# A change to a kernel

A Trainium2 kernel in raw Bass for eight cores. Each change is traced through the code before it is run; then its result is given, and at the end why.

## The inputs

The reference program's inputs, by name, type and shape, before any split over the cores:

~~~text
L0_attn_x: float32 [8, 2048, 1024]
L0_attn_time_decay: float32 [1024]
L0_attn_time_first: float32 [1024]
L0_attn_time_mix_k: float32 [1, 1, 1024]
L0_attn_time_mix_v: float32 [1, 1, 1024]
L0_attn_time_mix_r: float32 [1, 1, 1024]
L0_attn_W_k: float32 [1024, 1024]
L0_attn_W_v: float32 [1024, 1024]
L0_attn_W_r: float32 [1024, 1024]
L0_attn_W_o: float32 [1024, 1024]
L0_ffn_wqkv: float32 [2, 1024, 1536]
L0_ffn_q_scale: float32 [2, 64]
L0_ffn_k_scale: float32 [2, 64]
L0_ffn_wo: float32 [2, 512, 1024]
L0_ffn_ln_g: float32 [2, 1024]
L0_ffn_ln_b: float32 [2, 1024]
L0_ffn_w1: float32 [2, 1024, 5460]
L0_ffn_b1: float32 [2, 5460]
L0_ffn_w2: float32 [2, 2730, 1024]
L0_ffn_b2: float32 [2, 1024]
~~~

## The kernel

This version passes the check below. Parts that the changes do not touch are left out, as marked.

~~~python
import math
import numpy as np
from contextlib import ExitStack
import concourse.bass as bass
import concourse.mybir as mybir
from concourse.bass_utils import run_bass_kernel_spmd
F32 = mybir.dt.float32
BF16 = mybir.dt.bfloat16
AF = mybir.ActivationFunctionType
ALU = mybir.AluOpType
AX = mybir.AxisListType
T = 2048
D = 1024
CH = 8
# ... lines 15 to 22 left out
FT = 512
NF = T // FT
NT = T // 128
NPS = 4 * NF
# ... lines 27 to 74 left out
        self.sem = sem
# ... lines 76 to 78 left out
    def tick(self, *name):
        self.n += 1
        if name:
            self.table[name] = self.n
        return 1
    def at(self, *name):
        return self.table.get(name, 1) if self.dry else self.table[name]
# ... lines 86 to 92 left out
def build(nc):
    dt = lambda nm, shp, k=None: (nc.dram_tensor(nm, shp, F32, kind=k)
                                  if k else nc.dram_tensor(nm, shp, F32)).ap()
# ... lines 96 to 111 left out
    x1_h = nc.dram_tensor("x1", [T, D], BF16).ap()
    ya_h = dt("ya", [T + 1, D])
# ... lines 114 to 116 left out
    with es:
        sem = lambda nm: es.enter_context(nc.semaphore(nm))
        pe_done, dve_done, act_done, pool_done = (
            Done(sem("pe_done")), Done(sem("dve_done")),
            Done(sem("act_done")), Done(sem("pool_done")))
        ENGINES = (pe_done, dve_done, act_done, pool_done)
        smw_in, cbf_in, zero_out = sem("smw_in"), sem("cbf_in"), sem("zero_out")
        wk_in, wv_in, wr_in = ([sem(f"{nm}{h}_in") for h in range(2)]
                               for nm in ("wk", "wv", "wr"))
        wo_in = sem("wo_in")
# ... lines 127 to 134 stand in the diff
        yr_in = [[sem(f"yr{l}{k}_in") for k in range(3)] for l in range(2)]
        ya_out = [[sem(f"ya{l}{k}_out") for k in range(3)] for l in range(2)]
# ... lines 137 to 143 left out
        yf_out = [[sem(f"yf{l}{k}_out") for k in range(3)] for l in range(2)]
        x1_in = [sem(f"x1_{k}_in") for k in range(2)]
# ... lines 146 to 156 left out
        fsb = lambda nm, shp, dty: front.enter_context(
            nc.sbuf_tensor(nm, shp, dty))
        WK = fsb("WK", [128, CH, D], BF16)
        WV = fsb("WV", [128, CH, D], BF16)
        WR = fsb("WR", [128, CH, D], BF16)
        WO = fsb("WO", [128, CH, D], BF16)
        XA = fsb("XA", [128, 2, D], F32)
        XB = fsb("XB", [128, 2, D], F32)
# ... lines 165 to 176 left out
        SG = fsb("SG", [128, 2, 2, FT], BF16)
        RG = fsb("RG", [128, 2, 2, FT], BF16)
        VT = fsb("VT", [128, 2, 2, FT], BF16)
        BB = fsb("BB", [128, 2, FT + 2], BF16)
        AA = fsb("AA", [128, 2, FT + 2], BF16)
        UN = fsb("UN", [128, 2, FT], BF16)
        QD = fsb("QD", [128, 2, FT], F32)
        RQ = fsb("RQ", [128, 2, FT], BF16)
        Z = fsb("Z", [128, 2, D], F32)
        X1T = fsb("X1T", [128, 2, D], BF16)
        CPP = fsb("CPP", [128, CH], F32)
        CBB = fsb("CBB", [128, CH], BF16)
        CAA = fsb("CAA", [128, CH], BF16)
        NU = fsb("NU", [128, CH], F32)
        TM = fsb("TM", [128, 3, CH], F32)
# ... lines 192 to 199 stand in the diff
        PO = front.enter_context(nc.psum_tensor("po", [128, 1024], F32))
# ... lines 201 to 206 stand in the diff
                self.WQKV = asb("WQKV", [128, CH, 1536], BF16)
                asb("W1HOLE", [128, 32768], BF16)
# ... lines 209 to 211 left out
                self.QZ = asb("QZ", [128, 2, 4, 3, 128], BF16)
# ... lines 213 to 231 left out
                self.PS = pa.enter_context(
                    nc.psum_tensor(f"psa_l{l}", [128, 4096], F32))
                pa.close()
            def bank(self, b):
                return self.PS[:, 512 * b:512 * b + 512]
# ... lines 237 to 243 left out
            def qkv(self, n, i):
                return self.bank(i if n == 0 else 3 + i)
# ... lines 246 to 252 stand in the diff
                return self.bank(6).bitcast(BF16)
            def o(self):
                return self.bank(7)
        class Ffn:
            def __init__(self, l):
# ... lines 258 to 271 left out
                self.X1 = bsb("X1T", [128, 2, D], BF16)
                self.BS = bsb("BS", [128, 4, 12], F32)
                self.MV = bsb("MV", [128, 4, 4], F32)
                ps = lambda nm, w, dty: pb.enter_context(
                    nc.psum_tensor(f"{nm}_l{l}", [128, w], dty))
# ... lines 277 to 281 left out
        A, F = [], []
# ... lines 283 to 285 left out
        def xsrc(t):
            return (XB if t < 2 else Z if t in (4, 5) else XA)[:, t % 2, :]
        def xsem(t):
            if t < 2:
                return xb_in[t], 16
            if t in (4, 5):
                return xz_in[t % 2], 16
            return xa_in[t % 2], 16 * (t // 2 if t < 4 else t // 2 - 1)
        def kpair(ps, j):
# ... lines 295 to 301 stand in the diff
            return 5 * ps + j + 5
        def rot_r(ps, j):
# ... lines 304 to 307 left out
        for ps_ in range(NPS):
            for j_ in range(2):
                ROT[rot_v(ps_, j_)] = ("vt", ps_, j_)
                ROT[rot_r(ps_, j_)] = ("rg", ps_, j_)
# ... lines 312 to 333 left out
        def out_pe(pe, g):
            bb, tc = g // 4, g % 4
# ... lines 336 to 345 stand in the diff
                                  WKVR[:, bb % 2, kc, tc * 128:tc * 128 + 128],
                                  WO[:, kc, 512 * half:512 * half + 512],
                                  start=(kc == 0), stop=(kc == CH - 1))
                i.then_inc(pe_done.sem, pe_done.tick("o", g, half))
        def rwkv_pe(pe):
# ... lines 351 to 353 left out
            for ps in range(NPS + 5):
                b, p = ps // 4, ps % 4
                if ps < NPS:
                    if p == 0:
                        pe.wait_ge(dve_done.sem, dve_done.at("mix", 0, b))
                    if b == 0 and p % 2 == 0:
                        pe.wait_ge(wk_in[p // 2], 16)
                    if ps >= 2:
                        pe.wait_ge(dve_done.sem, dve_done.at("dd", ps - 2))
# ... lines 363 to 366 left out
                    if p == 0:
                        pe.wait_ge(dve_done.sem, dve_done.at("mix", 1, b))
                    if b == 0 and p % 2 == 0:
                        pe.wait_ge(wv_in[p // 2], 16)
                    for j in range(2):
                        rot_free_pe(pe, rot_v(ps, j))
                        gemm_pe(pe, rot(rot_v(ps, j)), WV, XV, 2 * p + j, "v", ps, j)
                    if p == 0:
                        pe.wait_ge(dve_done.sem, dve_done.at("mix", 2, b))
                    if b == 0 and p % 2 == 0:
                        pe.wait_ge(wr_in[p // 2], 16)
                    for j in range(2):
                        rot_free_pe(pe, rot_r(ps, j))
# ... lines 380 to 385 stand in the diff
            ch = []
# ... lines 387 to 393 left out
        def hq_pe(pe, l, n):
            R = A[l]
            pe.wait_ge(yt_in[l][n % 4], 32 * (n // 4 + 1))
            for c in range(CH):
                i = pe.transpose(R.hqt(n)[:, c * 128:c * 128 + 128],
                                 R.YT[:, n % 4, c * 128:c * 128 + 128], cbf("ident"))
            i.then_inc(pe_done.sem, pe_done.tick("ht", l, n))
# ... lines 401 to 404 left out
        def qkv_pe(pe, l, n, w):
            R = A[l]
            if w == 0:
                pe.wait_ge(dve_done.sem, dve_done.at("hq", l, n, 1))
                if n == 1 and l:
                    pe.wait_ge(act_done.sem, act_done.at("gelu", 0, NF - 1, NJ - 1))
                    pe.wait_ge(dve_done.sem, dve_done.at("ys", 0, NF - 1, 3, 1))
# ... lines 412 to 426 left out
        def score_pe(pe, l, n, hp):
# ... lines 428 to 430 left out
            if hp == 0:
                pe.wait_ge(act_done.sem, act_done.at("kr", l, n))
                pe.wait_ge(act_done.sem, act_done.at("qz", l, n))
# ... lines 434 to 437 left out
                else:
                    pe.wait_ge(dve_done.sem, dve_done.at("t2", l, 0, 1))
                    pe.wait_ge(act_done.sem, act_done.at("sq", l, 0, 0))
                    pe.wait_ge(pool_done.sem, pool_done.at("qz", l, 1))
# ... lines 442 to 497 left out
                    pe.wait_ge(dve_done.sem, dve_done.at("on", l, n - 1))
# ... lines 499 to 514 left out
            pe.wait_ge(dve_done.sem, dve_done.at("on", l, n))
# ... lines 516 to 529 left out
        def wo_pe(pe, l, n, half):
# ... lines 531 to 542 left out
                              R.WOF[:, kc, half * 512:half * 512 + 512],
                              start=(kc == 0), stop=(kc == 3))
# ... lines 545 to 564 stand in the diff
                  ).then_inc(pe_done.sem, pe_done.tick("qkt", l, 0))
            score_pe(pe, l, 0, 0)
# ... lines 567 to 628 left out
        def ffn_pe(pe, l):
            R = F[l]
            for fb in range(NF):
# ... lines 632 to 656 left out
                for tc in range(4):
# ... lines 658 to 682 left out
                    if tc in (0, 2) and fb + 1 < NF:
                        zt_pe(pe, l, fb + 1, tc // 2)
        def stats_v(v, BS, MV, srcs, *name):
            for h in range(2):
                if dve_done.n:
                    v.wait_ge(dve_done.sem, dve_done.n)
                v.bn_stats(BS[:, 6 * h:6 * h + 6], srcs[h]
                           ).then_inc(dve_done.sem, dve_done.tick())
            v.wait_ge(dve_done.sem, dve_done.n)
            v.bn_aggr(MV, BS[:]).then_inc(dve_done.sem, dve_done.tick(*name))
        def ln1_v(v, t):
            v.wait_ge(*xsem(t))
            stats_v(v, BS1, MV1[:, t, 0:2],
# ... lines 696 to 718 stand in the diff
                v.wait_ge(pool_done.sem, pool_done.at("hc", b))
                v.wait_ge(act_done.sem, act_done.at("sc", 2, b - 1))
# ... lines 721 to 725 left out
        def mix_v(v, m, b):
# ... lines 727 to 735 left out
            for q in range(2):
# ... lines 737 to 742 left out
                v.tensor_tensor(X[:, cs, :], X[:, cs, :], H[:, b % 2, cs, 2:FT + 2],
                                ALU.add
                                ).then_inc(dve_done.sem, dve_done.tick("mix", m, b))
        def decay_v(v, ps):
            p = ps % 4
            for j in range(2):
                oc = 2 * p + j
                v.wait_ge(pe_done.sem, pe_done.at("k", ps, j))
                if ps and j == 0:
                    v.wait_ge(pool_done.sem, pool_done.at("po", ps - 1))
                    v.wait_ge(dve_done.sem, dve_done.at("dd", ps - 1))
# ... lines 754 to 762 left out
            v.tensor_tensor(DD[:], PP[:, :, 0:FT],
                            PK[:, o:o + 1024].rearrange("p (j n) -> p j n", j=2),
                            ALU.subtract).then_inc(dve_done.sem, dve_done.tick("dd", ps))
            v.wait_ge(dve_done.sem, dve_done.at("dd", ps))
            if ps:
                v.wait_ge(dve_done.sem, dve_done.at("aa", ps - 1, 1))
# ... lines 769 to 779 left out
        def wkv_v(v, ps):
            b, p, k = ps // 4, ps % 4, ps % 2
            v.wait_ge(act_done.sem, act_done.at("rq", ps))
            v.wait_ge(dve_done.sem, dve_done.at("nm", ps))
            v.tensor_tensor(UN[:], UN[:], RQ[:], ALU.mult
                            ).then_inc(dve_done.sem, dve_done.tick("nq", ps))
            v.wait_ge(dve_done.sem, dve_done.at("nq", ps))
            v.wait_ge(act_done.sem, act_done.at("rg", ps, 1))
            if b >= 2:
                v.wait_ge(pe_done.sem, pe_done.at("o", 4 * (b - 2) + 3, 1))
            v.tensor_tensor(WKVR[:, b % 2, 2 * p:2 * p + 2, :], UN[:], RG[:, k], ALU.mult
                            ).then_inc(dve_done.sem, dve_done.tick("wk", ps))
        def state_v(v, ps):
# ... lines 793 to 803 left out
            if ps:
                v.wait_ge(dve_done.sem, dve_done.at("wk", ps - 1))
# ... lines 806 to 810 left out
            if ps:
                v.wait_ge(act_done.sem, act_done.at("rq", ps - 1))
# ... lines 813 to 818 left out
            for j in range(2):
                oc = 2 * p + j
                v.tensor_tensor_scan(AA[:, j, 2:FT + 2], E1[:, j, :], UN[:, j, :],
                                     CAA[:, oc:oc + 1], ALU.mult, ALU.add
                                     ).then_inc(dve_done.sem, dve_done.tick("aa", ps, j))
            v.wait_ge(pool_done.sem, pool_done.at("ai", ps))
            v.wait_ge(dve_done.sem, dve_done.at("aa", ps, 1))
# ... lines 826 to 831 left out
            v.tensor_tensor(UN[:], UN[:], VT[:, k], ALU.add
                            ).then_inc(dve_done.sem, dve_done.tick("nm", ps))
        def rwkv_v(v):
            v.wait_ge(smw_in, 16)
            v.tensor_scalar(NU[:], smw("u"), -1.0, None, ALU.mult
# ... lines 837 to 842 left out
                ln1_v(v, t)
            dx_v(v, 0)
# ... lines 845 to 851 stand in the diff
                    decay_v(v, ps)
                if 0 <= g < NT:
                    ln2_v(v, g)
                if 1 <= ps <= NPS:
                    wkv_v(v, ps - 1)
                if ps + 6 < NT:
                    ln1_v(v, ps + 6)
                last = p == 3 and ps + 1 < NPS
                if last:
                    dx_v(v, ps // 4 + 1)
                if 0 <= g < NT and not last:
                    z_v(v, g)
                if ps < NPS:
                    state_v(v, ps)
                if last:
                    mix_v(v, 0, ps // 4 + 1)
                    if 0 <= g < NT:
# ... lines 869 to 874 stand in the diff
            if n >= 2:
                v.wait_ge(pe_done.sem, pe_done.at("gv", l, n - 2))
            v.tensor_copy(R.HQ[:, n % 2, :, :],
                          R.hqt(n).rearrange("p (c n) -> p c n", c=8)
                          ).then_inc(dve_done.sem, dve_done.tick("hq", l, n, 1))
# ... lines 880 to 885 left out
        def rope_v(v, l, n, w):
# ... lines 887 to 893 left out
            if w == 0:
                if l and n == 0:
                    v.wait_ge(pe_done.sem, pe_done.at("w2", 0, NF - 1, 3, 1))
# ... lines 897 to 900 left out
            v.tensor_tensor(t1, qk, rt[:, 0, w].unsqueeze(1).to_broadcast([128, 8, 64]),
                            ALU.mult).then_inc(dve_done.sem, dve_done.tick())
            v.tensor_tensor(t2[:, :, 0:32], qk[:, :, 32:64],
                            rt[:, 1, w, 0:32].unsqueeze(1).to_broadcast([128, 8, 32]),
                            ALU.mult).then_inc(dve_done.sem, dve_done.tick())
            v.tensor_tensor(t2[:, :, 32:64], qk[:, :, 0:32],
                            rt[:, 1, w, 32:64].unsqueeze(1).to_broadcast([128, 8, 32]),
                            ALU.mult).then_inc(dve_done.sem, dve_done.tick("t2", l, n, w))
# ... lines 909 to 939 left out
        def on_v(v, l, n):
# ... lines 941 to 943 left out
                v.wait_ge(dve_done.sem, dve_done.at("on", l, n - 2))
# ... lines 945 to 948 left out
            v.tensor_tensor(R.OTK[:, n % 2, :].rearrange("p (h d) -> p h d", h=8),
                            R.o().rearrange("p (h d) -> p h d", h=8),
                            R.RC[:, n % 2, :].unsqueeze(2).to_broadcast([128, 8, 64]),
                            ALU.mult
                            ).then_inc(dve_done.sem, dve_done.tick("on", l, n))
        def ya_v(v, l, n, half):
# ... lines 955 to 959 left out
            v.tensor_tensor(yr, yr, R.wo(half), ALU.add
# ... lines 961 to 967 stand in the diff
                    rope_v(v, l, n, 1)
# ... lines 969 to 1045 left out
        def ffn_v(v, l):
            R = F[l]
            for fb in range(NF):
# ... lines 1049 to 1062 left out
                for tc in range(4):
                    n = 4 * fb + tc
                    for half in range(2):
                        v.wait_ge(pe_done.sem, pe_done.at("w2", l, fb, tc, half))
                        v.wait_ge(pool_done.sem, pool_done.at("yb2", l, n))
# ... lines 1068 to 1091 left out
        def rstd1_s(s, MV, ready, *name):
            s.wait_ge(dve_done.sem, ready)
            s.activation(MV[:, 2:3], MV[:, 1:2], AF.Ln, bias=smw("eps")
                         ).then_inc(act_done.sem, act_done.tick())
            s.wait_ge(act_done.sem, act_done.n)
            s.activation(MV[:, 2:3], MV[:, 2:3], AF.Exp, scale=-0.5
                         ).then_inc(act_done.sem, act_done.tick(*name))
        def h_s(s, t):
# ... lines 1100 to 1103 left out
            s.activation(HT[:, t % 2, :], xsrc(t), AF.Identity,
                         bias=MV1[:, t, 3:4], scale=MV1[:, t, 2:3]
                         ).then_inc(act_done.sem, act_done.tick("h", t))
        def ht_s(s, t):
            b, tc = t // 4, t % 4
            s.wait_ge(pe_done.sem, pe_done.at("tr", t))
            if b >= 2 and tc == 0:
                s.wait_ge(dve_done.sem, dve_done.at("mix", 2, b - 2))
# ... lines 1112 to 1115 left out
        def sc_s(s, m, b):
            X = (XK, XV, XR)[m]
            if b:
                s.wait_ge(pe_done.sem, pe_done.at("kvr"[m], 4 * b - 1, 1))
            for c in range(0 if b else CH // 2, CH):
                s.wait_ge(dve_done.sem, dve_done.at("dx", b, c // 4))
                s.activation(X[:, c, :], DX[:, c, :], AF.Copy, scale=TM[:, m, c:c + 1]
                             ).then_inc(act_done.sem, act_done.tick("sc", m, b))
        def vr_s(s, ps):
# ... lines 1125 to 1131 left out
            if ps >= 2:
                s.wait_ge(dve_done.sem, dve_done.at("wk", ps - 2))
            for j in range(2):
                s.wait_ge(pe_done.sem, pe_done.at("r", ps, j))
                s.activation(RG[:, k, j, :], rot(rot_r(ps, j)), AF.Sigmoid
                             ).then_inc(act_done.sem, act_done.tick("rg", ps, j))
        def sg_s(s, ps):
            p, k = ps % 4, ps % 2
            s.wait_ge(dve_done.sem, dve_done.at("dd", ps))
            for j in range(2):
                oc = 2 * p + j
                s.activation(SG[:, k, j, :], DD[:, j, :], AF.Sigmoid,
                             bias=NU[:, oc:oc + 1]
                             ).then_inc(act_done.sem, act_done.tick("sg", ps, j))
        def e_s(s, ps):
# ... lines 1147 to 1152 left out
            s.activation(E2[:], DP[:], AF.Exp, scale=-1.0
                         ).then_inc(act_done.sem, act_done.tick("e2", ps))
        def rq_s(s, ps):
            s.wait_ge(dve_done.sem, dve_done.at("qd", ps))
            s.activation(QD[:], QD[:], AF.Ln, bias=smw("one9")
# ... lines 1158 to 1161 left out
            s.activation(RQ[:], QD[:], AF.Exp, scale=-1.0
                         ).then_inc(act_done.sem, act_done.tick("rq", ps))
        def y0_s(s, g):
            s.wait_ge(dve_done.sem, dve_done.at("z", g, 1))
# ... lines 1166 to 1190 stand in the diff
            s.wait_ge(dve_done.sem, dve_done.at("tm"))
            for t in range(4):
# ... lines 1193 to 1196 left out
            sc_s(s, 0, 0)
            sc_s(s, 1, 0)
            h_s(s, 4)
# ... lines 1200 to 1206 stand in the diff
                if ps < NPS:
# ... lines 1208 to 1214 stand in the diff
                    sc_s(s, 0, ps // 4 + 1)
# ... lines 1216 to 1219 left out
                if 0 <= g < NT and not last:
                    y0_s(s, g)
# ... lines 1222 to 1231 stand in the diff
            if l and n == 0 and w == 0:
                s.wait_ge(pe_done.sem, pe_done.at("w2", 0, NF - 1, 3, 1))
            if n and w == 0:
                s.wait_ge(dve_done.sem, dve_done.at("sr", l, n - 1))
            s.activation(R.SQ[:, 512 * w:512 * w + 512], R.qkv(n, w), AF.Square
# ... lines 1237 to 1255 left out
        def qz_s(s, l, n):
            R = A[l]
            s.wait_ge(pe_done.sem, pe_done.at("qkt", l, n))
            for h in range(2):
                s.activation(R.QZ[64 * h:64 * h + 64, h, :, n % 3, :],
                             qk_src(l, n, 0)[64 * h:64 * h + 64], AF.Copy
                             ).then_inc(act_done.sem, act_done.tick("qz", l, n))
# ... lines 1263 to 1267 left out
        def ex_s(s, l, n, hp, h):
# ... lines 1269 to 1280 left out
            s.activation(R.PRB[:, u % 2, h, 0:nk], S[:, 640 * h:640 * h + nk],
                         AF.Exp, bias=R.MX[:, u % 2, h:h + 1],
                         accum_out=R.SM[:, n % 2, 2 * hp + h:2 * hp + h + 1]
# ... lines 1284 to 1341 left out
        def rstd_s(s, R, k, w, ready, *name):
            s.wait_ge(dve_done.sem, ready)
            s.wait_ge(act_done.sem, act_done.n)
            s.activation(R.MV[:, k:k + w, 2:3], R.MV[:, k:k + w, 1:2], AF.Ln,
                         bias=smw("eps")).then_inc(act_done.sem, act_done.tick())
            s.wait_ge(act_done.sem, act_done.n)
            s.activation(R.MV[:, k:k + w, 2:3], R.MV[:, k:k + w, 2:3], AF.Exp,
                         scale=-0.5).then_inc(act_done.sem, act_done.tick(*name))
        def hb_s(s, l, fb, p):
            R = F[l]
            for half in range(2):
                s.wait_ge(pe_done.sem, pe_done.at("zt", l, fb, p, half))
                for cc in range(4):
                    c = half * 4 + cc
                    s.activation(R.HB[:, c, p * 256:p * 256 + 256],
                                 tp(l, fb, p, half)[:, cc * 256:cc * 256 + 256],
                                 AF.Identity, scale=smw(f"lng{l}")[:, c:c + 1],
                                 bias=smw(f"lnb{l}")[:, c:c + 1]
                                 ).then_inc(act_done.sem,
                                            act_done.tick("hb", l, fb, p, half))
        def ffn_s(s, l):
            R = F[l]
            for fb in range(NF):
                for j in range(NJ):
# ... lines 1366 to 1372 left out
                    s.activation(R.GE[:, jp, :], R.BG[jp][:], AF.Gelu,
                                 bias=smw(f"b1i{l}")[:, 2 * j + 1:2 * j + 2]
# ... lines 1375 to 1379 left out
                for tc in range(4):
# ... lines 1381 to 1383 left out
                    if fb + 1 < NF:
# ... lines 1385 to 1388 left out
                        elif tc == 2:
                            hb_s(s, l, fb + 1, 1)
        def negmean_g(g, MV, ready, *name):
            g.wait_ge(act_done.sem, ready)
            g.tensor_scalar(MV[:, 3:4], MV[:, 0:1], MV[:, 2:3], -1.0, ALU.mult, ALU.mult
                            ).then_inc(pool_done.sem, pool_done.tick(*name))
# ... lines 1395 to 1408 stand in the diff
            if t >= 2:
                g.wait_ge(act_done.sem, act_done.at("h", t - 2))
            negmean_g(g, MV1[:, t, :], act_done.at("r1", t), "n1", t)
        def carry_g(g, ps):
            p = ps % 4
            cs = slice(2 * p, 2 * p + 2)
            if ps:
                g.wait_ge(dve_done.sem, dve_done.at("dd", ps - 1))
            g.tensor_copy(PP[:, :, 0:1], CPP[:, cs].unsqueeze(2)
                          ).then_inc(pool_done.sem, pool_done.tick("pi", ps))
            g.wait_ge(dve_done.sem, dve_done.at("pp", ps, 1))
            g.wait_ge(pool_done.sem, pool_done.at("pi", ps))
            g.tensor_copy(CPP[:, cs].unsqueeze(2), PP[:, :, FT:FT + 1]
                          ).then_inc(pool_done.sem, pool_done.tick("po", ps))
            if ps:
                g.wait_ge(dve_done.sem, dve_done.at("nm", ps - 1))
            g.tensor_copy(BB[:, :, 1:2], CBB[:, cs].unsqueeze(2)
                          ).then_inc(pool_done.sem, pool_done.tick("bi", ps))
            g.tensor_copy(AA[:, :, 1:2], CAA[:, cs].unsqueeze(2)
                          ).then_inc(pool_done.sem, pool_done.tick("ai", ps))
        def carry2_g(g, ps):
            cs = slice(2 * (ps % 4), 2 * (ps % 4) + 2)
            g.wait_ge(dve_done.sem, dve_done.at("bb", ps, 1))
            g.wait_ge(pool_done.sem, pool_done.at("ai", ps))
            g.tensor_copy(CBB[:, cs].unsqueeze(2), BB[:, :, FT + 1:FT + 2]
                          ).then_inc(pool_done.sem, pool_done.tick("bq", ps))
            g.wait_ge(dve_done.sem, dve_done.at("aa", ps, 1))
            g.tensor_copy(CAA[:, cs].unsqueeze(2), AA[:, :, FT + 1:FT + 2]
                          ).then_inc(pool_done.sem, pool_done.tick("bo", ps))
        def half_g(g, W, src, done, h):
            if h == 0 and W is WK:
                g.wait_ge(xb_in[1], 16)
# ... lines 1441 to 1443 left out
        def front_g(g):
# ... lines 1445 to 1454 left out
            half_g(g, WV, wvT_h, wv_in, 0)
            n1_g(g, 1)
            half_g(g, WR, wrT_h, wr_in, 0)
# ... lines 1458 to 1460 left out
            half_g(g, WV, wvT_h, wv_in, 1)
            half_g(g, WR, wrT_h, wr_in, 1)
            n1_g(g, 4)
# ... lines 1464 to 1475 stand in the diff
                    g.wait_ge(act_done.sem, act_done.at("ht", 4 * b - 1))
# ... lines 1477 to 1480 left out
                if ps + 6 < NT:
# ... lines 1482 to 1500 stand in the diff
                if uses > 0:
                    e.wait_ge(sems[k], 16 * uses)
# ... lines 1503 to 1505 left out
        def wa_g(g, l):
            g.dma_start(out=A[l].WQKV[:], in_=wqkv_h[l].rearrange("(c p) o -> p c o", p=128)
                        ).then_inc(wa_in[l], 16)
            if l == 0:
                wof_g(g, 0)
        def yt_g(g, l, n):
# ... lines 1512 to 1520 stand in the diff
                g.wait_ge(yf_out[0][n % 3], 16 * (n // 3 + 1))
                if n:
                    g.wait_ge(yf_out[0][(n - 1) % 3], 16 * ((n - 1) // 3 + 1))
            if n >= 4:
                g.wait_ge(pe_done.sem, pe_done.at("s", l, n - 7, 2) if n >= 7
                          else pe_done.at("ht", l, n - 4))
            g.dma_start(out=R.YT[:, n % 4, 0:512], in_=ya_h[r0 + 1:r0 + 129, 0:512]
                        ).then_inc(yt_in[l][n % 4], 16)
            g.dma_start(out=R.YT[:, n % 4, 512:1024], in_=ya_h[r0:r0 + 128, 512:1024]
                        ).then_inc(yt_in[l][n % 4], 16)
        def rt_g(g, l, fb):
            R = A[l]
            g.wait_ge(rot_in[l][fb % 2], 16 * (fb // 2 + 1))
            if fb == 0:
                g.wait_ge(qks_in[l], 16)
            rt = R.RT[:, fb % 2, :, :]
            g.tensor_tensor(rt, rt, R.QKS[:].unsqueeze(1).to_broadcast([128, 4, 256]),
                            ALU.mult
                            ).then_inc(pool_done.sem, pool_done.tick("rt", l, fb))
# ... lines 1540 to 1547 left out
        def qkn_g(g, l, n):
# ... lines 1549 to 1554 left out
            g.tensor_tensor(R.QKB[:, p, :].rearrange("p (h d) -> p h d", h=16),
                            R.T1[:, p, :].rearrange("p (h d) -> p h d", h=16),
                            R.RN[:, n % 4, :].unsqueeze(2).to_broadcast([128, 16, 64]),
                            ALU.mult
                            ).then_inc(pool_done.sem, pool_done.tick("qn", l, n))
        def attn_g(g, l):
            R = A[l]
            if l:
                for n in range(4):
                    yt_g(g, l, n)
# ... lines 1565 to 1577 stand in the diff
            for n in range(4, 7):
                yt_g(g, l, n)
            for n in range(NT):
                if n % 4 == 1 and n + 4 < NT:
                    rt_g(g, l, n // 4 + 1)
                if n + 2 < NT:
                    qkb_g(g, l, n + 2)
                if n + 7 < NT:
                    yt_g(g, l, n + 7)
# ... lines 1587 to 1590 left out
            g.wait_ge(pe_done.sem, pe_done.at("gv", l, NT - 1))
            w1_g(g, l, 4)
# ... lines 1593 to 1598 stand in the diff
                        ).then_inc(w1_in[l][i], 16)
        def yb2_g(g, l, n):
            R = F[l]
            g.wait_ge(ys_in[l][n % 3], 16 * (n // 3 + 1))
            g.tensor_tensor(R.YS[:, n % 3, :], R.YS[:, n % 3, :], R.B2[:], ALU.add
                            ).then_inc(pool_done.sem, pool_done.tick("yb2", l, n))
        def fo_g(g, m):
# ... lines 1606 to 1608 left out
            g.tensor_tensor(R.YS[:, m % 3, :], R.YS[:, m % 3, :], R.X1[:, m % 2, :],
                            ALU.add
                            ).then_inc(pool_done.sem, pool_done.tick("fo", m))
        def ffn_g(g, l):
# ... lines 1613 to 1622 left out
            for n in range(4 * NF):
                if l == 0 and n == 4 * NF - 4:
                    g.wait_ge(pe_done.sem, pe_done.at("w1a", 0, NF - 1, NJ - 1))
# ... lines 1626 to 1637 left out
        def xb_y(y, t):
            if t >= 2:
                y.wait_ge(dve_done.sem, dve_done.at("z", t - 2, 1))
            y.dma_start(out=XB[:, t % 2, :], in_=x_h[t * 128:t * 128 + 128, :]
                        ).then_inc(xb_in[t % 2], 16)
        def front_y(y):
# ... lines 1644 to 1647 left out
            y.dma_start(out=ya_h[0:1, :], in_=QD[0:1, :, :].rearrange("p a b -> p (a b)")
                        ).then_inc(zero_out, 16)
            y.dma_start(out=yb_h[0:1, :], in_=QD[0:1, :, :].rearrange("p a b -> p (a b)")
                        ).then_inc(zero_out, 16)
            for ps in range(NPS + 6):
# ... lines 1653 to 1674 stand in the diff
                        in_=ya_h[1 + n * 128:1 + n * 128 + 128, :]
                        ).then_inc(yr_in[l][n % 3], 16)
# ... lines 1677 to 1683 left out
        def tables_y(y, l):
            y.dma_start(out=A[l].QKS[:], in_=qks_h[l:l + 1, :].to_broadcast([128, 256])
                        ).then_inc(qks_in[l], 16)
            rt_y(y, l, 0)
            rt_y(y, l, 1)
        def attn_y(y, l):
            R = A[l]
            if l:
                y.wait_ge(pe_done.sem, pe_done.at("w2", 0, NF - 1, 3, 1))
                wait_stores(y, yf_out[0], 4 * NF)
# ... lines 1694 to 1738 left out
        def ffn_y(y, l):
            R = F[l]
            y.wait_ge(pe_done.sem, pe_done.at("wo", l, NT - 1, 1))
            wait_stores(y, ya_out[l], 4 * NF)
# ... lines 1743 to 1746 left out
            for fb in range(NF):
                if fb + 1 < NF:
                    yl_y(y, l, fb + 1, 0, 2)
                for tc in range(4):
# ... lines 1751 to 1755 left out
                    if l == 0:
# ... lines 1757 to 1760 left out
                        if n == 4 * NF - 4:
                            y.wait_ge(pe_done.sem, pe_done.at("w1a", 0, NF - 1, NJ - 1))
# ... lines 1763 to 1768 left out
            if l == 1:
                wait_stores(y, yf_out[1], 4 * NF)
# ... lines 1771 to 1888 left out
~~~

## The check

Each version is built for the chip and then run in the instruction-level simulator with its race detector on. The run must end, and the outputs must be finite and agree with the reference within bounds. A version can fail by a data race, a semaphore race, a deadlock, NaN or inf, wrong values, a read of memory that it has not written, or a refusal by the build. The simulator fills memory that was never written with NaN and refuses most reads of bytes that still belong to an earlier tile. The race detector takes semaphore waits and drains, with what follows from them, as order. Queue order serves between TensorE's matmuls and transposes, except in the row-tile case below; on another engine it does not order a compute instruction's write after an earlier compute instruction's read, whatever the distance. It also counts as data races, when nothing orders them, two engines on one PSUM bank and 32-partition quadrant, reads included; two matmuls from different row tiles of one tiling mode into one bank and quadrant; and two Pool instructions in which different Q7 cores both read or both write the same 16 partitions, the cores being counted from each operand's start partition. A wait on an engine's compute instruction covers its earlier compute instructions. Most reads of SBUF or PSUM bytes last written under another tensor's name are refused, padding included.

## Change 1, to the kernel above

~~~diff
--- before.py
+++ after.py
@@ -127,8 +127,8 @@
         xa_in = [sem(f"xa{k}_in") for k in range(2)]
         xb_in = [sem(f"xb{k}_in") for k in range(2)]
         xz_in = [sem(f"xz{k}_in") for k in range(2)]
-        x1_out = [sem(f"x1_{k}_out") for k in range(2)]
-        y0_out = [sem(f"y0_{k}_out") for k in range(2)]
+        x1_out = [sem(f"x1_{k}_out") for k in range(6)]
+        y0_out = [sem(f"y0_{k}_out") for k in range(6)]
         wa_in = [sem(f"wa{l}_in") for l in range(2)]
         wof_in = [sem(f"wof{l}_in") for l in range(2)]
         yt_in = [[sem(f"yt{l}{k}_in") for k in range(4)] for l in range(2)]
@@ -192,8 +192,8 @@
         BS1 = fsb("BS1", [128, 12], F32)
         BS2 = fsb("BS2", [128, 12], F32)
         MV1 = fsb("MV1", [128, NT, 4], F32)
-        MV2 = fsb("MV2", [128, 2, 4], F32)
-        MV3 = fsb("MV3", [128, 2, 4], F32)
+        MV2 = fsb("MV2", [128, 4, 4], F32)
+        MV3 = fsb("MV3", [128, 4, 4], F32)
         ZJ = fsb("ZJ", [128, D], BF16)
         PK = front.enter_context(nc.psum_tensor("pk", [128, 2048], F32))
         PR = front.enter_context(nc.psum_tensor("pr", [128, 1024], F32))
@@ -201,6 +201,7 @@
         front.close()
         class Attn:
             def __init__(self, l):
+                self.l = l
                 pa = ExitStack()
                 asb = lambda nm, shp, dty: pa.enter_context(
                     nc.sbuf_tensor(nm + f"_l{l}", shp, dty))
@@ -246,7 +247,7 @@
             def wo(self, half):
                 return self.bank(3 + half)
             def hqt(self, n):
-                return self.bank((2, 6, 7)[n]).bitcast(BF16)
+                return self.bank((2, 6, 7)[n] if self.l else (4, 5, 7)[n]).bitcast(BF16)
             def qkt(self):
                 return self.bank(5).bitcast(BF16)
             def ptr(self):
@@ -295,7 +296,29 @@
             o = 1024 * (ps % 2) + 512 * j
             return PK[:, o:o + 512]
         def po(g):
-            return PK[:, 0:1024] if g in (13, 15) else PO[:, 0:1024]
+            if g in (10, 13):
+                return PK[:, 0:1024]
+            if g in (11, 14):
+                return PK[:, 1024:2048]
+            return PO[:, 0:1024]
+        def zb(g):
+            if g < 12:
+                return Z[:, g % 2, :]
+            return WR[:, 2 * (g - 12):2 * (g - 12) + 2, :].rearrange(
+                "p c o -> p (c o)").bitcast(F32)
+        def x1b(g):
+            return X1T[:, g % 2, :] if g < 12 else WV[:, 4 + g - 12, :]
+        def xres(g):
+            return XB[:, g % 2, :] if g < 14 else XA[:, g % 2, :]
+        def y0_landed(e, g):
+            e.wait_ge(y0_out[g % 6], 16 * (g // 6 + 1))
+        def x1_landed(e, g):
+            e.wait_ge(x1_out[g % 6], 16 * (g // 6 + 1))
+        def x1_made(e, g):
+            if g < 10:
+                e.wait_ge(act_done.sem, act_done.at("x1", g))
+            else:
+                e.wait_ge(dve_done.sem, dve_done.at("x1", g))
         def rot(n):
             return PR[:, 512 * (n % 2):512 * (n % 2) + 512]
         def rot_v(ps, j):
@@ -336,10 +359,10 @@
             pe.wait_ge(dve_done.sem, dve_done.at("wk", 4 * bb + 3))
             if g == 0:
                 pe.wait_ge(wo_in, 16)
-            elif g == 13:
-                pe.wait_ge(dve_done.sem, dve_done.at("dd", NPS - 2))
+            elif g in (10, 11):
+                pe.wait_ge(dve_done.sem, dve_done.at("dd", NPS + g - 12))
             else:
-                pe.wait_ge(dve_done.sem, dve_done.at("z", g - 2 if g > 13 else g - 1, 1))
+                pe.wait_ge(dve_done.sem, dve_done.at("z", g - 3 if g > 11 else g - 1, 1))
             for half in range(2):
                 for kc in range(CH):
                     i = pe.matmul(po(g)[:, 512 * half:512 * half + 512],
@@ -380,6 +403,10 @@
                         gemm_pe(pe, rot(rot_r(ps, j)), WR, XR, 2 * p + j, "r", ps, j)
                     if ps + 5 < NT:
                         tr_pe(pe, ps + 5)
+                if ps == NPS + 4:
+                    pe.wait_ge(act_done.sem, act_done.at("rg", NPS - 1, 1))
+                    hq_pe(pe, 0, 0)
+                    hq_pe(pe, 0, 1)
                 if 0 <= ps - 5 < NT:
                     out_pe(pe, ps - 5)
         def window(n):
@@ -545,20 +572,15 @@
             i.then_inc(pe_done.sem, pe_done.tick("wo", l, n, half))
         def attn_pe(pe, l):
             R = A[l]
-            for n in range(3):
-                if l == 0:
-                    if n == 0:
-                        pe.wait_ge(dve_done.sem, dve_done.at("dd", NPS - 1))
-                    elif n == 1:
-                        pe.wait_ge(act_done.sem, act_done.at("rg", NPS - 1, 1))
-                        pe.wait_ge(dve_done.sem, dve_done.at("z", NT - 2, 1))
-                    else:
-                        pe.wait_ge(dve_done.sem, dve_done.at("z", NT - 1, 1))
-                    hq_pe(pe, l, n)
             pe.wait_ge(wa_in[l], 16)
             for n in range(l, 2):
+                if l == 0:
+                    pe.wait_ge(dve_done.sem, dve_done.at("z", NT - 2, 1))
                 for w in range(3):
                     qkv_pe(pe, l, n, w)
+                if l == 0 and n == 0:
+                    pe.wait_ge(dve_done.sem, dve_done.at("z", NT - 1, 1))
+                    hq_pe(pe, 0, 2)
             pe.wait_ge(pool_done.sem, pool_done.at("qn", l, 0))
             qk_tr(pe, R.ptr()[:, 0:512], R.QKB[:, 0, 0:512])
             qk_tr(pe, R.ptr()[:, 512:1024], R.QKB[:, 0, 512:1024]
@@ -696,23 +718,35 @@
                     [xsrc(t)[:, 0:512], xsrc(t)[:, 512:1024]], "m1", t)
         def ln2_v(v, g):
             v.wait_ge(pe_done.sem, pe_done.at("o", g, 1))
-            if g >= 2:
-                v.wait_ge(act_done.sem, act_done.at("x1", g - 2))
-            stats_v(v, BS2, MV2[:, g % 2, 0:2], [po(g)[:, 0:512], po(g)[:, 512:1024]],
+            if g >= 4:
+                x1_made(v, g - 4)
+            stats_v(v, BS2, MV2[:, g % 4, 0:2], [po(g)[:, 0:512], po(g)[:, 512:1024]],
                     "m2", g)
         def z_v(v, g):
-            v.wait_ge(xb_in[g % 2], 16 * (g // 2 + 1))
+            if g < 14:
+                v.wait_ge(xb_in[g % 2], 16 * (g // 2 + 1))
             v.wait_ge(act_done.sem, act_done.at("r2", g))
-            if g >= 2:
+            if g >= 12:
+                v.wait_ge(pe_done.sem, pe_done.at("r", NPS - 1, 1))
+            elif g >= 2:
                 v.wait_ge(act_done.sem, act_done.at("y0", g - 2))
-                v.wait_ge(y0_out[g % 2], 16 * (g // 2))
+                y0_landed(v, g - 2)
             else:
                 v.wait_ge(act_done.sem, act_done.at("h", 4 + g))
             for h in range(2):
                 hs = slice(512 * h, 512 * h + 512)
-                v.scalar_tensor_tensor(Z[:, g % 2, hs], po(g)[:, hs], MV2[:, g % 2, 2:3],
-                                       XB[:, g % 2, hs], ALU.mult, ALU.add
+                v.scalar_tensor_tensor(zb(g)[:, hs], po(g)[:, hs], MV2[:, g % 4, 2:3],
+                                       xres(g)[:, hs], ALU.mult, ALU.add
                                        ).then_inc(dve_done.sem, dve_done.tick("z", g, h))
+        def x1_v(v, g):
+            v.wait_ge(dve_done.sem, dve_done.at("z", g, 1))
+            v.wait_ge(pool_done.sem, pool_done.at("n2", g))
+            if g < 12:
+                x1_landed(v, g - 2)
+            else:
+                v.wait_ge(pe_done.sem, pe_done.at("v", NPS - 1, 1))
+            v.tensor_scalar(x1b(g), zb(g), MV2[:, g % 4, 3:4], None, ALU.add
+                            ).then_inc(dve_done.sem, dve_done.tick("x1", g))
         def dx_v(v, b):
             v.wait_ge(act_done.sem, act_done.at("ht", 4 * b + 3))
             if b:
@@ -845,7 +879,7 @@
             mix_v(v, 0, 0)
             mix_v(v, 1, 0)
             mix_v(v, 2, 0)
-            for ps in range(NPS + 6):
+            for ps in range(NPS):
                 p = ps % 4
                 g = ps - 6
                 if ps < NPS:
@@ -869,6 +903,16 @@
                         z_v(v, g)
                     mix_v(v, 1, ps // 4 + 1)
                     mix_v(v, 2, ps // 4 + 1)
+            wkv_v(v, NPS - 1)
+            ln2_v(v, 10)
+            for g in range(10, NT):
+                if g + 1 < NT:
+                    ln2_v(v, g + 1)
+                else:
+                    hq_v(v, 0, 0)
+                    hq_v(v, 0, 1)
+                z_v(v, g)
+                x1_v(v, g)
         def hq_v(v, l, n):
             R = A[l]
             v.wait_ge(pe_done.sem, pe_done.at("ht", l, n))
@@ -961,7 +1005,7 @@
                             ).then_inc(dve_done.sem, dve_done.tick("ya", l, n, half))
         def attn_v(v, l):
             for n in range(3):
-                if l == 0 or n == 2:
+                if n == 2:
                     hq_v(v, l, n)
                 if n < 2:
                     rope_v(v, l, n, 0)
@@ -1166,25 +1210,26 @@
             s.wait_ge(pool_done.sem, pool_done.at("nz", g))
             if g:
                 s.wait_ge(act_done.sem, act_done.at("sz", g - 1))
-            s.activation(ZJ[:], Z[:, g % 2, :], AF.Square, bias=MV3[:, g % 2, 0:1],
-                         accum_out=MV3[:, g % 2, 1:2]
+            s.activation(ZJ[:], zb(g), AF.Square, bias=MV3[:, g % 4, 0:1],
+                         accum_out=MV3[:, g % 4, 1:2]
                          ).then_inc(act_done.sem, act_done.tick("sz", g))
             s.wait_ge(act_done.sem, act_done.at("sz", g))
-            s.activation(MV3[:, g % 2, 2:3], MV3[:, g % 2, 1:2], AF.Ln,
+            s.activation(MV3[:, g % 4, 2:3], MV3[:, g % 4, 1:2], AF.Ln,
                          scale=1.0 / D, bias=smw("eps")
                          ).then_inc(act_done.sem, act_done.tick("l3", g))
             s.wait_ge(act_done.sem, act_done.at("l3", g))
-            s.activation(MV3[:, g % 2, 2:3], MV3[:, g % 2, 2:3], AF.Exp, scale=-0.5
+            s.activation(MV3[:, g % 4, 2:3], MV3[:, g % 4, 2:3], AF.Exp, scale=-0.5
                          ).then_inc(act_done.sem, act_done.tick("r3", g))
-            if g >= 2:
-                s.wait_ge(x1_out[g % 2], 16 * (g // 2))
-            s.activation(X1T[:, g % 2, :], Z[:, g % 2, :], AF.Identity,
-                         bias=MV2[:, g % 2, 3:4]
-                         ).then_inc(act_done.sem, act_done.tick("x1", g))
+            if g < 10:
+                if g >= 2:
+                    x1_landed(s, g - 2)
+                s.activation(x1b(g), zb(g), AF.Identity,
+                             bias=MV2[:, g % 4, 3:4]
+                             ).then_inc(act_done.sem, act_done.tick("x1", g))
             s.wait_ge(pool_done.sem, pool_done.at("n3", g))
-            s.wait_ge(act_done.sem, act_done.at("x1", g))
-            s.activation(Z[:, g % 2, :], Z[:, g % 2, :], AF.Identity,
-                         bias=MV3[:, g % 2, 3:4], scale=MV3[:, g % 2, 2:3]
+            x1_made(s, g)
+            s.activation(zb(g), zb(g), AF.Identity,
+                         bias=MV3[:, g % 4, 3:4], scale=MV3[:, g % 4, 2:3]
                          ).then_inc(act_done.sem, act_done.tick("y0", g))
         def rwkv_s(s):
             s.wait_ge(smw_in, 16)
@@ -1200,7 +1245,7 @@
             sc_s(s, 2, 0)
             ht_s(s, 4)
             h_s(s, 5)
-            for ps in range(NPS + 6):
+            for ps in range(NPS):
                 p = ps % 4
                 g = ps - 6
                 last = p == 3 and ps + 1 < NPS
@@ -1208,7 +1253,7 @@
                     vr_s(s, ps)
                     sg_s(s, ps)
                 if 0 <= g < NT:
-                    rstd1_s(s, MV2[:, g % 2, :], dve_done.at("m2", g), "r2", g)
+                    rstd1_s(s, MV2[:, g % 4, :], dve_done.at("m2", g), "r2", g)
                 if ps < NPS:
                     e_s(s, ps)
                 if last:
@@ -1222,10 +1267,15 @@
                 if ps < NPS:
                     rq_s(s, ps)
                 if last:
+                    sc_s(s, 1, ps // 4 + 1)
+                    sc_s(s, 2, ps // 4 + 1)
                     if 0 <= g < NT:
                         y0_s(s, g)
-                    sc_s(s, 1, ps // 4 + 1)
-                    sc_s(s, 2, ps // 4 + 1)
+            for g in range(10, NT + 1):
+                if g < NT:
+                    rstd1_s(s, MV2[:, g % 4, :], dve_done.at("m2", g), "r2", g)
+                if g > 10:
+                    y0_s(s, g - 1)
         def sq_s(s, l, n, w):
             R = A[l]
             s.wait_ge(pe_done.sem, pe_done.at("g" + "qkv"[w], l, n))
@@ -1395,14 +1445,14 @@
         def nz_g(g, q):
             g.wait_ge(dve_done.sem, dve_done.at("m1", q))
             g.wait_ge(pool_done.sem, pool_done.at("n2", q))
-            if q >= 2:
-                g.wait_ge(act_done.sem, act_done.at("y0", q - 2))
-            g.tensor_tensor(MV3[:, q % 2, 0:1], MV2[:, q % 2, 3:4], MV1[:, q, 0:1],
+            if q >= 4:
+                g.wait_ge(act_done.sem, act_done.at("y0", q - 4))
+            g.tensor_tensor(MV3[:, q % 4, 0:1], MV2[:, q % 4, 3:4], MV1[:, q, 0:1],
                             ALU.subtract
                             ).then_inc(pool_done.sem, pool_done.tick("nz", q))
         def n3_g(g, q):
             g.wait_ge(act_done.sem, act_done.at("r3", q))
-            g.tensor_tensor(MV3[:, q % 2, 3:4], MV3[:, q % 2, 0:1], MV3[:, q % 2, 2:3],
+            g.tensor_tensor(MV3[:, q % 4, 3:4], MV3[:, q % 4, 0:1], MV3[:, q % 4, 2:3],
                             ALU.mult
                             ).then_inc(pool_done.sem, pool_done.tick("n3", q))
         def n1_g(g, t):
@@ -1464,12 +1514,16 @@
             g.dma_start(out=WO[:], in_=woT_h.rearrange("(c p) o -> p c o", p=128)
                         ).then_inc(wo_in, 16)
             n1_g(g, 5)
-            for ps in range(NPS + 6):
+            for ps in range(NPS):
                 q = ps - 6
-                if ps < NPS:
-                    carry_g(g, ps)
+                carry_g(g, ps)
+                if ps == NPS - 1:
+                    g.wait_ge(pe_done.sem, pe_done.at("v", NPS - 1, 1))
+                    g.wait_ge(dve_done.sem, dve_done.at("mix", 2, NF - 1))
+                    wa_g(g, 0)
+                    qz_g(g, 0)
                 if 0 <= q < NT:
-                    negmean_g(g, MV2[:, q % 2, :], act_done.at("r2", q), "n2", q)
+                    negmean_g(g, MV2[:, q % 4, :], act_done.at("r2", q), "n2", q)
                     nz_g(g, q)
                 if ps % 4 == 2 and ps + 2 < NPS:
                     b = ps // 4 + 1
@@ -1482,19 +1536,27 @@
                     n1_g(g, ps + 6)
                 if 0 <= q < NT:
                     n3_g(g, q)
-                if ps < NPS:
-                    carry2_g(g, ps)
-                elif ps == NPS:
-                    g.wait_ge(pe_done.sem, pe_done.at("r", NPS - 1, 1))
-                    g.wait_ge(dve_done.sem, dve_done.at("mix", 2, NF - 1))
-                    wa_g(g, 0)
-                elif ps == NPS + 1:
-                    g.wait_ge(dve_done.sem, dve_done.at("wk", NPS - 1))
-                    g.wait_ge(act_done.sem, act_done.at("rq", NPS - 1))
-                    yt_g(g, 0, 0)
-                    yt_g(g, 0, 1)
-                elif ps <= NPS + 3:
-                    yt_g(g, 0, ps - NPS)
+                carry2_g(g, ps)
+            g.wait_ge(dve_done.sem, dve_done.at("aa", NPS - 1, 1))
+            for n in range(3):
+                yt_g(g, 0, n)
+            for q in range(10, NT + 1):
+                if q == NT - 2:
+                    rt_g(g, 0, 0)
+                if q < NT:
+                    negmean_g(g, MV2[:, q % 4, :], act_done.at("r2", q), "n2", q)
+                    nz_g(g, q)
+                if q > 10:
+                    n3_g(g, q - 1)
+            yt_g(g, 0, 3)
+        def qz_g(g, l):
+            R = A[l]
+            g.wait_ge(pool_done.sem, pool_done.at("yb2", 0, NT - 1) if l
+                      else pool_done.at("ai", NPS - 1))
+            for h in range(2):
+                g.memset(R.QZ[64 - 64 * h:128 - 64 * h, h, :, :, :], 0.0
+                         ).then_inc(pool_done.sem, pool_done.tick("qz", l, h))
+                g.wait_ge(pool_done.sem, pool_done.at("qz", l, h))
         def wait_stores(e, sems, n):
             for k in range(len(sems)):
                 uses = (n - k + len(sems) - 1) // len(sems)
@@ -1512,9 +1574,9 @@
             R = A[l]
             r0 = n * 128
             if l == 0:
-                g.wait_ge(y0_out[n % 2], 16 * (n // 2 + 1))
+                y0_landed(g, n)
                 if n:
-                    g.wait_ge(y0_out[(n - 1) % 2], 16 * ((n - 1) // 2 + 1))
+                    y0_landed(g, n - 1)
                 else:
                     g.wait_ge(zero_out, 32)
             else:
@@ -1565,13 +1627,8 @@
                 g.wait_ge(pe_done.sem, pe_done.at("w2", 0, NF - 1, 3, 1))
                 wof_g(g, 1)
                 g.wait_ge(pool_done.sem, pool_done.at("yb2", 0, NT - 1))
-            else:
-                g.wait_ge(pool_done.sem, pool_done.at("n3", NT - 1))
-            for h in range(2):
-                g.memset(R.QZ[64 - 64 * h:128 - 64 * h, h, :, :, :], 0.0
-                         ).then_inc(pool_done.sem, pool_done.tick("qz", l, h))
-                g.wait_ge(pool_done.sem, pool_done.at("qz", l, h))
-            rt_g(g, l, 0)
+                qz_g(g, 1)
+                rt_g(g, 1, 0)
             for n in range(2):
                 qkb_g(g, l, n)
                 qkn_g(g, l, n)
@@ -1593,6 +1650,9 @@
             w1_g(g, l, 5)
         def w1_g(g, l, i):
             je = min(4 * i + 4, NJ)
+            if l == 0 and i == 0:
+                wait_stores(g, y0_out, NT)
+                wait_stores(g, x1_out, NT)
             g.dma_start(out=F[l].W1G[i][:],
                         in_=w1i_h[l].rearrange("(c p) s -> p c s", p=128)
                         [:, :, 1024 * i:2 * je * 128]
@@ -1653,22 +1713,21 @@
                 g = ps - 6
                 if ps + 6 < NT:
                     xa_y(y, ps + 6)
+                if ps == NPS:
+                    y.wait_ge(dve_done.sem, dve_done.at("wk", NPS - 1))
+                    tables_y(y, 0)
                 if 0 <= g < NT:
-                    if g + 2 < NT:
+                    if g + 2 < 14:
                         xb_y(y, g + 2)
-                    y.wait_ge(act_done.sem, act_done.at("x1", g))
-                    y.dma_start(out=x1_h[g * 128:g * 128 + 128, :], in_=X1T[:, g % 2, :]
-                                ).then_inc(x1_out[g % 2], 16)
+                    x1_made(y, g)
+                    y.dma_start(out=x1_h[g * 128:g * 128 + 128, :], in_=x1b(g)
+                                ).then_inc(x1_out[g % 6], 16)
                     y.wait_ge(act_done.sem, act_done.at("y0", g))
-                    y.dma_start(out=ya_h[1 + g * 128:1 + g * 128 + 128, :],
-                                in_=Z[:, g % 2, :]).then_inc(y0_out[g % 2], 16)
-                if ps == NPS + 1:
-                    y.wait_ge(dve_done.sem, dve_done.at("wk", NPS - 1))
-                    y.wait_ge(act_done.sem, act_done.at("rq", NPS - 1))
-                    tables_y(y, 0)
+                    y.dma_start(out=ya_h[1 + g * 128:1 + g * 128 + 128, :], in_=zb(g)
+                                ).then_inc(y0_out[g % 6], 16)
         def yr_y(y, l, n):
             if l == 0:
-                y.wait_ge(y0_out[n % 2], 16 * (n // 2 + 1))
+                y0_landed(y, n)
             if n >= 3:
                 y.wait_ge(ya_out[l][n % 3], 16 * (n // 3))
             y.dma_start(out=A[l].YR[:, n % 3, :],
~~~

### Trace

1. Hunks in order.
- `x1_out`, `y0_out`: 2 to 6 semaphores each.
- `MV2`, `MV3`: 2 to 4 slots (32 bytes more each per partition).
- `self.l`; `hqt` for l=0 moves from banks 2, 6, 7 to 4, 5, 7.
- `po`: g=10, 13 on PK[0:1024]; 11, 14 on PK[1024:2048]; the rest on PO. New `zb`, `x1b`, `xres`, `y0_landed`, `x1_landed`, `x1_made`.
- `out_pe` waits; `hq_pe` 0 and 1 move into `rwkv_pe` at ps=20; `attn_pe` prologue rearranged.
- `ln2_v`, `z_v`, new `x1_v`; VectorE tail loop; `attn_v`.
- `y0_s`, `rwkv_s` tail, `sc_s` before `y0_s`.
- Pool: `nz_g`, `n3_g`, early `wa_g`/`qz_g`, `yt_g`, `rt_g`; `w1_g` store waits.
- SP: `xb_y` stops at 13, tables at ps=16, stores through `zb`/`x1b`.

2. Semaphore rings. `y0_landed(g)` waits `16 * (g // 6 + 1)`. Can the increment of g+6 meet the wait of g? Store 6 follows z(6). By then VectorE has passed `y0_landed(v, g - 2)` for 0 (in z(2)). Stores 12, 13, 14, 15 share with 6, 7, 8, 9, whose landings were waited in z(8), z(9), z(10), z(11). For x1, `x1_landed` in x1(8)..x1(11) covers 6..9 before stores 12..15. `wait_stores` gives (16-k+5)//6 = 3 for k=0..3 and 2 for k=4, 5, which totals 16. No ambiguity. Any unprinted reader of `x1_out` cannot be checked.

3. PSUM in the tail. PK is banks 0-3, PR 4-5, PO 6-7.
- out(10) at ps=15 writes banks 0-1, last used by k(14), and waits dd(14).
- k(15) uses banks 2-3; out(11) waits dd(15).
- out(12) takes PO after z(9); 13 takes banks 0-1 after z(10); 14 takes banks 2-3 after z(11); 15 takes PO after z(12).

`g - 3 if g > 11` gives exactly these. The z wait covers the earlier `bn_stats` reads on VectorE.

4. `hqt(0)`, `hqt(1)` in banks 4, 5. The wait on `at("rg", NPS - 1, 1)` covers ScalarE's reads of PR. Do QKV matmuls hit those banks unread? `qkv(n,i)` is banks 0-2 for n=0 and 3-5 for n=1. The n=0 group waits z(14), freeing banks 0-3 from 13 and 14. The n=1 group waits hq(0,1), which follows hq(0,0) on VectorE, so banks 4 and 5 are copied out first. `hq_pe(pe, 0, 2)` takes bank 7 after z(15), and that wait also frees bank 6 for `ptr`. This closes.

5. Storage for g >= 12. `zb(12)` is WR chunks 0-1: 2 x 1024 bf16 = 4096 bytes = 1024 fp32; `zb(15)` ends at chunk 7. `z_v` waits r(15,1), the last WR read. `x1b(12..15)` is WV chunks 4..7, and `x1_v` waits v(15,1).

WQKV is 8 x 1536 x 2 = 24576 bytes. If the pools start at one base, it covers WK (16384) and WV chunks 0-3 (8192), ending exactly where `x1b(12)` begins. The hole of 65536 bytes then holds the rest of WV, WR, WO, XA and XB. W1 would overwrite it, but `w1_g` with l=0, i=0 waits all y0 and x1 stores first, and those follow every read of these buffers.

6. Early `wa_g`. Pool now waits v(15,1) instead of r(15,1). WQKV lies only under WK and WV, so that suffices. Does WOF or QZ lie under XR, still read by r(15)? Their addresses follow from left-out lines; the remaining wait `at("mix", 2, NF - 1)` protects H and DX. This cannot be settled from print, nor can YT's address after its wait becomes `aa(15,1)`.

QZ's memsets start at partitions 64 and 0, so their Q7 cores differ from other Pool instructions'. `qz_g` waits `ai(15)` before and each memset after, so consecutive Pool instructions are ordered as the Trainium skill's GPSIMD page requires.

7. Residuals. z(14) and z(15) read XA[0] and XA[1]. `xa_y` runs for t up to 15, and t=14, 15 are the last loads of those slots. `ln1_v` waited `xsem(14)` and `xsem(15)` on VectorE. SP stops XB at t=13. This closes.

8. MV2 and MV3 reuse at distance 4. `ln2_v(14)` waits x1(10), which waited n2(10); so columns 0:2 are no longer read by Pool. r2(14) rewrites column 2 after m2(14), which follows z(10). n2(14) rewrites column 3. Could nz(10) still be reading it? ScalarE waited nz(10) in `y0_s(10)` before `rstd1_s` of 14, and Pool waits r2(14). `nz_g` waits y0(q-4), which covers `sz`, `n3` and the final activation's reads of MV3.

9. x1 moved to VectorE. `x1_v(10)` writes X1T[0] after `x1_landed(8)`. `y0_s` reads `zb` for the square, and rewrites it in place only after `x1_made(s, g)`, a dve wait for g >= 10. SP stores after the same wait. Operands are fp32 in, bf16 out, with an fp32 `[128,1]` scalar: legal.

10. Deadlock search.
- ps=15: Pool holds at v(15). PE needs only older evacuations and dd(13) for it. VectorE z(9) needs r2(9) from ScalarE, and ScalarE's `vr_s`, `sg_s`, `rstd1_s` need PE and VectorE only. Pool then releases n2(9), nz(9), n3(9), so y0(9) and rq(15) follow. `state_v(15)` needs ai(15), issued before the hold.
- Tail: VectorE runs ln2(11), z(10), x1(10). z(10) needs r2(10), and x1(10) needs n2(10); ScalarE runs r2(10), r2(11), y0(10). Pool's n3(10) after nz(11) needs r3(10), which ScalarE reaches after r2(11). No cycle.
- PE at ps=20 waits yt 0 and 1, which need stores 0 and 1 and Pool past aa(15). Then out(15) needs z(12), already ahead of `ln2_v(15)`. VectorE's hq copies need ht(0,0), ht(0,1), issued before out(15). Last, z(15) needs r2(15).
- `rt_g` at q=14 needs SP's tables, issued after wk(15) at ps=16, before store 10.
- `sc_s` ahead of `y0_s` waits only PE's r and VectorE's dx, neither needing that y0.

11. HQ written before z(15). VectorE has by then passed o(15,1) in `ln2_v(15)` and wk(15), so WKVR and the recurrence buffers are finished. Earlier code already wrote HQ while ScalarE could be using Z, X1T and MV2, so an HQ that lay there would have raced before. HQ's exact bytes are not printed.

12. Weighing. No printed line yields a failure. The riskiest new access is z(12..15) in WR with x1 in WV's upper half beside the early WQKV load. It is closed by the r(15,1) and v(15,1) waits and the `wait_stores` in `w1_g`. Residual risk is the unprinted placement of WOF, QZ and YT under the relaxed waits. If that fails, it would be as a data race. The forecast is a pass.

Verdict before the run: it passes the check (chance of passing: 73 in 100).

### Result

The version passed the check. It also gave the right result on a Trainium2 chip.

## Why change 1 passed

A near version failed with a data race:

~~~text
RaceCondition: Serialization hazard (Pool instruction with Q7 core 4 writing SBUF partitions 64-79 then Pool instruction with Q7 core 0 writing SBUF partitions 64-79): the earlier instruction is Pool instruction #157 and engine Pool is only synchronized with Pool instructions through #154 when the current instruction issues; two Q7 cores both reading, or both writing, the same 16 SBUF partitions at the same time can corrupt data and hang the Pool engine (seen on trn2 hardware). Make the Pool engine wait for the earlier instruction's completion before it issues the current one.
Earlier instruction:
[cut]
~~~

From that version to this one:

~~~diff
--- before.py
+++ after.py
@@ -1552,4 +1552,6 @@
         def qz_g(g, l):
             R = A[l]
+            g.wait_ge(pool_done.sem, pool_done.at("yb2", 0, NT - 1) if l
+                      else pool_done.at("ai", NPS - 1))
             for h in range(2):
                 g.memset(R.QZ[64 - 64 * h:128 - 64 * h, h, :, :, :], 0.0
~~~

The easiest place to break is the early `qz_g(g, 0)`, now called inside the ps = NPS - 1 trip right after `carry_g` and `wa_g`. `carry_g` ends with `tensor_copy` into `BB` and `AA` on all 128 partitions from start 0, ticking "bi" and "ai". The first memset is `R.QZ[64 - 64 * h:128 - 64 * h, ...]` with h = 0, so it starts at partition 64; cores are counted from the operand's start, so Q7 core 0 writes partitions 64-79, which core 4 wrote in the carry copies.

The waits on `pe_done` and `dve_done` in front of `wa_g` do not cover those copies. The line that does is `g.wait_ge(pool_done.sem, pool_done.at("yb2", 0, NT - 1) if l else pool_done.at("ai", NPS - 1))`.

The near version lacks only that wait. Its message names core 4 then core 0 writing partitions 64-79, with Pool synchronized through #154 and the earlier instruction #157. In `carry_g` the last copy that Pool itself waits for is "pi", and "po", "bi" and "ai" follow it, so #154 fits "pi" and #157 the "ai" copy. The current instruction is the h = 0 memset, the one that starts at partition 64; the part of the message shown does not print the operands. The rule comes from the message and the check: a Pool wait or an explicit drain must separate two instructions in which different cores write the same 16 partitions.

The trace in hindsight. The forecast was right. Step 6 decided it: it names `ai(15)` before the memsets and a wait after each. Its reason is thin: it cites "QZ's memsets start at partitions 64 and 0, so their Q7 cores differ", while the Trainium skill's GPSIMD page speaks of reading what another core wrote; the rule on two writers is the check's. Step 4's bank 6 remark is loose but holds, since z(15) follows every read of PO.

Steps 5, 6 and 11 rested on left-out placements (`WOF`, `QZ`, `YT`, `HQ`, and WQKV's base); the pass settles them for the detector, and the chip run gave the right result. Two details are false, though neither changes a conclusion. Step 6 says that both memsets' cores differ from other Pool instructions', but the h = 1 memset starts at partition 0 and has the same cores as the full-width work; only the h = 0 memset differs. Step 10 says that the moved `sc_s` calls wait only for PE's r, but `sc_s(s, 1, ps // 4 + 1)` waits for PE's v.

To carry over. When a Pool instruction whose operand starts at a partition other than 0 is moved behind full-width Pool work, check for a wait on that work's own Pool completion; waits on other engines need not cover it.
